# A change to a kernel

A Trainium2 kernel in Tile. Each change is traced through the code before it is run; then its result is given, and at the end why.

## The inputs

From the reference program:

~~~python
kernel_name = 'mk_prb_d2_jaxref_r4_28a8d3'
~~~

The reference program's inputs, by name, type and shape:

~~~text
L0_attn_hidden_states: float32 [4, 512, 512]
L0_attn_position_ids: int32 [4, 512]
L0_attn_q_w: float32 [512, 512]
L0_attn_k_w: float32 [512, 512]
L0_attn_v_w: float32 [512, 512]
L0_attn_o_w: float32 [512, 512]
L0_attn_W1: float32 [32, 16, 16]
L0_attn_b1: float32 [32, 1, 16]
L0_attn_ttt_norm_weight: float32 [32, 16]
L0_attn_ttt_norm_bias: float32 [32, 16]
L0_attn_ttt_lr_weight: float32 [32, 1, 512]
L0_attn_ttt_lr_bias: float32 [32, 1]
L0_attn_learnable_token_idx: float32 [16]
L0_attn_post_norm_weight: float32 [512]
L0_attn_post_norm_bias: float32 [512]
L0_ffn_gate_w: float32 [1408, 512]
L0_ffn_up_w: float32 [1408, 512]
L0_ffn_down_w: float32 [512, 1408]
L0_ffn_gate_s: float32 [1408]
L0_ffn_up_s: float32 [1408]
L0_ffn_down_s: float32 [512]
L1_attn_W_DKV: float32 [512, 128]
L1_attn_b_DKV: float32 [128]
L1_attn_W_UK: float32 [128, 2048]
L1_attn_b_UK: float32 [2048]
L1_attn_W_UV: float32 [128, 2048]
L1_attn_b_UV: float32 [2048]
L1_attn_W_DQ: float32 [512, 384]
L1_attn_b_DQ: float32 [384]
L1_attn_W_UQ: float32 [384, 2048]
L1_attn_b_UQ: float32 [2048]
L1_attn_W_QR: float32 [128, 64]
L1_attn_W_KR: float32 [128, 64]
L1_attn_W_O: float32 [2048, 512]
L1_attn_b_O: float32 [512]
L1_ffn_gate_up_proj: float32 [4, 512, 1024]
L1_ffn_down_proj: float32 [4, 512, 512]
~~~

## The kernel

This version passes the check below.

~~~python
import math
from contextlib import ExitStack
from itertools import chain
import numpy as np
import concourse.bass as bass
import concourse.tile as tile
from concourse import mybir
from concourse.masks import make_identity
from concourse._compat import with_exitstack
F32 = mybir.dt.float32
AF = mybir.ActivationFunctionType
ALU = mybir.AluOpType
AX = mybir.AxisListType
PSUM = bass.MemoryType.PSUM
P = 128
B, L, HS = 4, 512, 512
NT = B * L
NC = HS // P
NH, HD, K = 32, 16, 16
NM = L // K
NG = 16
W2 = NG * HD
CH = 4
CT = CH * K
NCHUNK = NM // CH
CW = B * CT
NS = 8
RW = 2 * 64 + 4
START = 20.0
GAPS, LAST_GAPS = (11.0, 4.0, 8.0), (8.0, 2.0, 3.0)
TTT_EPS = 1e-6
LN_EPS = 1e-5
INTER = 1408
NI = INTER // P
H, D, KVC, QC, RD = 16, 128, 128, 384, 64
HALF = RD // 2
THETA = 10000.0
NHG = 4
HPG = H // NHG
KQ = P - HALF
E, EI = 4, 512
@with_exitstack
def trunk_kernel(ctx: ExitStack, tc: tile.TileContext, a: dict, out: bass.AP):
    nc = tc.nc
    const = ctx.enter_context(tc.tile_pool(name="const", bufs=1))
    def load(pool, name, shape, src=None, eng=None):
        t = pool.tile(shape, F32, tag=name, name=name)
        (eng or nc.sync).dma_start(out=t, in_=a[name] if src is None else src)
        return t
    ident = const.tile([P, P], F32, tag="ident", name="ident")
    make_identity(nc, ident)
    eps_ln = const.tile([P, 1], F32, tag="eps_ln", name="eps_ln")
    nc.vector.memset(eps_ln, LN_EPS)
    dram = ctx.enter_context(tc.tile_pool(name="dram", bufs=1, space=bass.MemoryType.DRAM))
    yd = dram.tile([B, L, HS], F32, tag="yd", name="yd")
    xe_d = dram.tile([2 * NCHUNK, P, NC, E, 32], F32, tag="xe_d", name="xe_d")
    bo = const.tile([P, HS], F32, tag="bo", name="bo")
    eps_ttt = const.tile([P, 1], F32, tag="eps_ttt", name="eps_ttt")
    nc.vector.memset(eps_ttt, TTT_EPS)
    def rows_of(ap, b):
        return ap[b].rearrange("(j e) d -> j e d", e=E)
    with ExitStack() as px:
        one = px.enter_context(tc.tile_pool(name="b_one", bufs=1))
        wk = px.enter_context(tc.tile_pool(name="b_wk", bufs=2))
        ps_pj = px.enter_context(tc.tile_pool(name="b_pspj", bufs=2, space=PSUM))
        ps_ff = px.enter_context(tc.tile_pool(name="b_psff", bufs=2, space=PSUM))
        ps_dn = px.enter_context(tc.tile_pool(name="b_psdn", bufs=1, space=PSUM))
        ps_st = px.enter_context(tc.tile_pool(name="b_psst", bufs=1, space=PSUM))
        quarters = [slice(32 * q, 32 * q + 32) for q in range(4)]
        def mm(out, lhsT, rhs, start=True, stop=True):
            nc.tensor.matmul(out, lhsT=lhsT, rhs=rhs, start=start, stop=stop, skip_group_check=True)
        def psum():
            return ps_pj.tile([P, 512], F32, tag="pj", name="pj")
        xTs, xns = {}, {}
        def load_rows(t, src, ch, u):
            for b2 in range(2):
                nc.sync.dma_start(
                    out=t[b2 * CT : (b2 + 1) * CT, :], in_=src[2 * u + b2, ch * CT : (ch + 1) * CT, :]
                )
        def row_norm(dst, src, nm):
            st = wk.tile([P, 6], F32, tag="ln_st", name=f"ln_st{nm}")
            mv = wk.tile([P, 2], F32, tag="ln_mv", name=f"ln_mv{nm}")
            nc.vector.bn_stats(out=st, in_=src)
            nc.vector.bn_aggr(out=mv, in_=st)
            rs = wk.tile([P, 1], F32, tag="ln_rs", name=f"ln_rs{nm}")
            nc.scalar.activation(rs, mv[:, 1:2], AF.Sqrt, bias=eps_ln, scale=1.0)
            nc.vector.reciprocal(rs, rs)
            nc.vector.tensor_scalar(dst, src, mv[:, 0:1], rs, ALU.subtract, ALU.mult)
        def transposed(src):
            pt = psum().rearrange("p (c t) -> p c t", c=NC)
            for c in range(NC):
                nc.tensor.transpose(pt[:, c, :], src[:, c * P : (c + 1) * P], ident)
            return pt
        def norm_rows(ch):
            for u in range(2):
                xt = wk.tile([P, HS], F32, tag="xt", name=f"xt{ch}_{u}", bufs=4)
                load_rows(xt, a["x"], ch, u)
                row_norm(xt, xt, f"{ch}_{u}")
                xns[ch, u] = xt
        def norm_turn(ch):
            xTs[ch] = wk.tile([P, NC, CW], F32, tag="xT", name=f"xT{ch}", bufs=3)
            for u in range(2):
                nc.scalar.copy(xTs[ch][:, :, u * P : (u + 1) * P], transposed(xns.pop((ch, u))))
                yield 0.6
        norm_rows(0)
        wk_w = load(one, "wk", [P, NC, HS], a["wk"].rearrange("(c p) o -> p c o", p=P))
        wv_w = load(one, "wv", [P, NC, HS], a["wv"].rearrange("(c p) o -> p c o", p=P))
        def by_head(name):
            return a[name].rearrange("(al r) (be bp h d) -> al r be bp h d", al=4, be=4, bp=2, h=2)[:, 0, :, 0]
        row = {nm: wk.tile([P, HS], F32, tag="yf", name=f"row_{nm}", bufs=4)[:1] for nm in ("gamma", "beta", "dsc", "small")}
        rows_small = row["small"][:, : P + K]
        for name in ("gamma", "beta"):
            nc.scalar.dma_start(
                out=row[name].rearrange("o (be al x) -> o be al x", be=NC, al=4),
                in_=by_head(name).rearrange("al be h d -> be al (h d)").unsqueeze(0),
            )
        nc.scalar.dma_start(out=rows_small[:, :P], in_=a["lrb"].rearrange("p o -> o p"))
        nc.scalar.dma_start(out=rows_small[:, P:], in_=a["tok"].unsqueeze(0))
        bones = load(one, "bones", [P, P], eng=nc.scalar)
        m2 = load(one, "m2", [P, 2], eng=nc.scalar)
        gamma_row = wk.tile([P, HS], F32, tag="xr", name="gamma_row")
        gbeta_row = one.tile([P, HS], F32, tag="gbeta_row", name="gbeta_row")
        lrw = load(one, "lrw", [P, NC, P], a["lrw"].rearrange("(c p) m -> p c m", p=P))
        wq_w = load(one, "wq", [P, NC, HS], a["wq"].rearrange("(c p) o -> p c o", p=P))
        one_row = one.tile([1, P], F32, tag="one_row", name="one_row")
        nc.vector.memset(one_row, 1.0)
        def spread_row(dst, src):
            pr = psum()[:, : src.shape[-1]]
            mm(pr, one_row, src)
            nc.vector.tensor_copy(dst, pr)
        spread_row(gamma_row, row["gamma"])
        spread_row(gbeta_row, row["beta"])
        lrb = one.tile([P, P + K], F32, tag="lrb", name="lrb")
        spread_row(lrb, rows_small)
        tok = lrb[:, P:]
        sel8 = one.tile([NS, P], F32, tag="sel8", name="sel8")
        tok8 = one.tile([NS, 2, 4, HD], F32, tag="tok8", name="tok8")
        for h in range(2):
            r = slice(4 * h, 4 * h + 4)
            nc.gpsimd.dma_start(
                out=sel8[r], in_=a["bones"].rearrange("(be h r) p -> h be r p", be=4, h=2)[h, :, 0]
            )
            for j, name in enumerate(("gamma", "b1")):
                nc.gpsimd.dma_start(out=tok8[r, j], in_=by_head(name)[:, :, h].rearrange("al be d -> be al d"))
        w0 = one.tile([P, NC, HD], F32, tag="w0", name="w0")
        for al in range(4):
            for h in range(2):
                src = a["W1"].rearrange("p (be bp h d) -> p be bp h d", be=4, bp=2, h=2)
                p0 = 32 * al + 16 * h
                nc.gpsimd.dma_start(out=w0[p0 : p0 + 16], in_=src[32 * al : 32 * al + 16, :, 0, h, :])
        cmask = load(one, "cmask", [P, 2, K], eng=nc.gpsimd)
        tinv = load(one, "tinv", [P, K], eng=nc.gpsimd)
        by_tok = one.tile([P, 2, 4, HD], F32, tag="by_tok", name="by_tok")
        nc.vector.tensor_mul(gbeta_row, gbeta_row, gamma_row)
        nc.vector.tensor_sub(wv_w, wk_w, wv_w)
        nc.vector.tensor_mul(wv_w, wv_w, gamma_row.unsqueeze(1).to_broadcast([P, NC, HS]))
        lrb_s = one.tile([P, NS, 4], F32, tag="lrb_s", name="lrb_s")
        nc.vector.tensor_copy(lrb_s, lrb[:, :P].rearrange("p (al r) -> p r al", r=32)[:, :NS, :])
        for _ in norm_turn(0):
            pass
        rows_d = [dram.tile([CH, NS, K, B, RW], F32, tag=f"rows{ch}", name=f"rows{ch}") for ch in range(NCHUNK)]
        z_d = [dram.tile([NC * P, B, CT], F32, tag=f"z{ch}", name=f"z{ch}") for ch in range(NCHUNK)]
        k1, q1, rows = {}, {}, {}
        def features(ch, w, got, tag, bufs):
            t = got[ch] = wk.tile([P, NC, CW], F32, tag=tag, name=f"{tag}_{ch}", bufs=bufs)
            for be in range(NC):
                pp = psum()[:, :CW]
                for c in range(NC):
                    mm(pp, w[:, c, be * P : (be + 1) * P], xTs[ch][:, c, :], c == 0, c == NC - 1)
                nc.scalar.copy(t[:, be, :], pp)
                yield 1.72
        def keys(ch):
            return features(ch, wk_w, k1, "k1", 2)
        def queries(ch):
            return features(ch, wq_w, q1, "q1", 3)
        def token_tile(ch, u):
            t = wk.tile([P, NS, RW], F32, tag="rows", name=f"rows_{ch}_{u}")
            view = t.rearrange("p (be h) x -> p be h x", h=2)
            tcols = slice(u * P, (u + 1) * P)
            def split(ap):
                return ap.rearrange("p (be al h d) -> p be al h d", be=NC, al=4, h=2)
            pk = psum()
            for be in range(NC):
                nc.tensor.transpose(pk[:, be * P : (be + 1) * P], k1[ch][:, be, tcols], ident)
            for h in range(2):
                nc.scalar.copy(
                    view[:, :, h, 0:64].rearrange("p be (al d) -> p be al d", d=HD), split(pk)[:, :, :, h, :]
                )
            yield 0.6
            pv = psum()
            for c in range(NC):
                mm(pv, xTs[ch][:, c, tcols], wv_w[:, c, :], c == 0, c == NC - 1)
            for h in range(2):
                nc.vector.tensor_add(
                    view[:, :, h, 64:128].rearrange("p be (al d) -> p be al d", d=HD),
                    split(pv)[:, :, :, h, :],
                    split(gbeta_row)[:, :, :, h, :],
                )
            yield 3.43
            pl = psum()[:, : NS * 4].rearrange("p (s al) -> p s al", s=NS)
            for c in range(NC):
                mm(
                    pl,
                    xTs[ch][:, c, tcols],
                    lrw[:, c, :].rearrange("p (al r) -> p r al", r=32)[:, :NS, :],
                    c == 0,
                    c == NC - 1,
                )
            nc.vector.tensor_add(t[:, :, 128:RW], pl, lrb_s)
            nc.scalar.activation(t[:, :, 128:RW], t[:, :, 128:RW], AF.Sigmoid)
            for b2 in range(2):
                for i in range(CH):
                    p0 = b2 * CT + i * K
                    nc.sync.dma_start(
                        out=rows_d[ch][i, :, :, 2 * u + b2, :].rearrange("s t x -> t s x"), in_=t[p0 : p0 + K]
                    )
            yield 1.0
        def spread(ap):
            return ap.unsqueeze(2).to_broadcast([P, NG, HD])
        def prepare(n):
            ch, i = divmod(n, CH)
            kv = wk.tile([P, B, RW], F32, tag="kv", name=f"kv_{n}", bufs=3)
            nc.sync.dma_start(out=kv, in_=rows_d[ch][i].rearrange("s t b x -> (s t) b x"))
            def at(t, r):
                return t[r].rearrange("p be (b t) -> p b be t", b=B)[:, :, :, i * K : (i + 1) * K]
            sk = wk.tile([P, B, NC, 2, K], F32, tag="sk", name=f"sk_{n}")
            for h in range(2):
                nc.gpsimd.tensor_scalar_mul(sk[:, :, :, h, :], at(k1[ch], slice(0, P)), m2[:, h : h + 1])
            for al, r in enumerate(quarters):
                nc.gpsimd.tensor_copy(
                    wq_bd[r, :, al, HD:].rearrange("p (b be) t -> p b be t", b=B), at(q1[ch], r)
                )
            km = wk.tile([P, B, 4, 2, HD], F32, tag="km", name=f"km_{n}")
            for h in range(2):
                nc.gpsimd.tensor_scalar_mul(
                    km[:, :, :, h, :], kv[:, :, 0:64].rearrange("p b (al d) -> p b al d", d=HD), m2n[:, h : h + 1]
                )
            return dict(
                sk=sk.rearrange("p b be h t -> p (b be) (h t)"), km=km.rearrange("p b al h d -> p (b al) (h d)"), kv=kv
            )
        def weights_out(n):
            flat = wacc.rearrange("p b be d -> p (b be) d")
            for al, r in enumerate(quarters):
                (nc.vector.tensor_copy if al < 2 else nc.scalar.copy)(wq_bd[r, :, al, :HD], flat[r])
            wh = wk.tile([P, NG, 2, HD], F32, tag="wh", name=f"wh_{n}")
            for h in range(2):
                nc.scalar.mul(wh[:, :, h, :], flat, m2[:, h : h + 1])
            return wh.rearrange("p g h d -> p g (h d)")
        def first_product(n, pre):
            pz = ps_st.tile([P, NG, 2 * HD], F32, tag="pz", name=f"pz_{n}")
            mm(pz[:, :, :HD], bones, gsum.rearrange("p b al d -> p (b al) d"), True, False)
            for b in range(B):
                for be, r in enumerate(quarters):
                    mm(
                        pz[r, 4 * b : 4 * b + 4, :],
                        pre["sk"][:, 4 * b + be, :],
                        wq_bd[:, 4 * b + be],
                        False,
                        True,
                    )
            return pz
        def gradient(n, pz, pre):
            z = pz[:, :, :HD]
            s = wk.tile([P, NG], F32, tag="s", name=f"s_{n}")
            nc.vector.tensor_reduce(s, z, AX.X, ALU.add)
            xh = wk.tile([P, NG, HD], F32, tag="xh", name=f"xh_{n}", bufs=1)
            nc.vector.scalar_tensor_tensor(xh, spread(s), -1.0 / HD, z, ALU.mult, ALU.add)
            sq = wk.tile([P, NG, HD], F32, tag="sq", name=f"sq_{n}", bufs=1)
            nc.scalar.activation(sq, xh, AF.Square)
            v = wk.tile([P, NG], F32, tag="v", name=f"v_{n}")
            nc.vector.tensor_reduce(v, sq, AX.X, ALU.add)
            r = wk.tile([P, NG], F32, tag="r", name=f"r_{n}")
            nc.scalar.activation(r, v, AF.Sqrt, bias=eps_ttt, scale=1.0 / HD)
            nc.vector.reciprocal(r, r)
            rl = wk.tile([P, B, 4], F32, tag="rl", name=f"rl_{n}")
            nc.vector.tensor_mul(rl, r.rearrange("p (b al) -> p b al", b=B), pre["kv"][:, :, 128:RW])
            nc.vector.tensor_mul(xh, xh, spread(r))
            pair = wk.tile([P, 2, NG, HD], F32, tag="pair", name=f"pair_{n}", bufs=1)
            def by_batch(ap):
                return ap.rearrange("p (b al) d -> p b (al d)", b=B)
            nc.vector.tensor_mul(
                by_batch(pair[:, 0]),
                by_batch(xh),
                g2.rearrange("p al d -> p (al d)").unsqueeze(1).to_broadcast([P, B, 4 * HD]),
            )
            nc.vector.tensor_add(by_batch(pair[:, 0]), by_batch(pair[:, 0]), pre["kv"][:, :, 64:128])
            nc.vector.tensor_mul(pair[:, 1], pair[:, 0], xh)
            s12 = wk.tile([P, 2, NG], F32, tag="s12", name=f"s12_{n}")
            nc.vector.tensor_reduce(
                s12.rearrange("p k g -> p (k g)"), pair.rearrange("p k g d -> p (k g) d"), AX.X, ALU.add
            )
            u = wk.tile([P, NG, HD], F32, tag="u", name=f"u_{n}", bufs=1)
            nc.vector.scalar_tensor_tensor(u, spread(s12[:, 0, :]), -1.0 / HD, pair[:, 0], ALU.mult, ALU.add)
            nc.vector.tensor_mul(xh, xh, spread(s12[:, 1, :]))
            nc.vector.scalar_tensor_tensor(u, xh, -1.0 / HD, u, ALU.mult, ALU.add)
            g = wk.tile([P, NG, HD], F32, tag="grad", name=f"grad_{n}")
            nc.vector.tensor_mul(g, u, spread(rl.rearrange("p b al -> p (b al)")))
            return g
        def update(n, g, pre):
            for be, r in enumerate(quarters):
                (nc.vector.tensor_copy if be < 2 else nc.scalar.copy)(g_bd[r, :, be, :], g[r])
            for b in range(B):
                for al, r in enumerate(quarters):
                    mm(
                        wacc[r, b].rearrange("p be d -> p (be d)"),
                        pre["km"][:, 4 * b + al, :],
                        g_bd[:, 4 * b + al].rearrange("p be d -> p (be d)"),
                        False,
                        True,
                    )
            flat = gsum.rearrange("p b al d -> p (b al) d")
            nc.vector.scalar_tensor_tensor(flat, g, ntok, flat, ALU.mult, ALU.add)
        zch, zbs = {}, {}
        def queries_out(n, wh):
            po = ps_st.tile([P, NC, 4, K + 1], F32, tag="pso", name=f"pso_{n}")
            for b, r in enumerate(quarters):
                for be in range(NC):
                    mm(po[r, be, :, :K], wh[:, 4 * b + be, :], wq_bd[:, 4 * b + be, :, HD:], be == 0, False)
            return po
        def out_operands(n, g, pz):
            gh = wk.tile([P, NG, 2, HD], F32, tag="gh", name=f"gh_{n}")
            for h in range(2):
                nc.gpsimd.tensor_scalar_mul(gh[:, :, h, :], g, m2[:, h : h + 1])
            for be, r in enumerate(quarters):
                nc.vector.scalar_tensor_tensor(
                    a_bd[r, :, be, :K],
                    pz[r, :, HD:],
                    1.0,
                    mneg[r].unsqueeze(1).to_broadcast([32, NG, K]),
                    ALU.add,
                    ALU.mult,
                )
            return gh
        def emit_out(n, po, gh):
            ch, i = divmod(n, CH)
            for al in range(4):
                for b, r in enumerate(quarters):
                    mm(
                        po[r, :, al, :],
                        gh[:, 4 * b + al].rearrange("p h d -> p (h d)"),
                        a_bd[:, 4 * b + al],
                        False,
                        True,
                    )
            if i == 0:
                zch[ch] = wk.tile([P, NG, CT], F32, tag="zch", name=f"zch_{ch}", bufs=1)
            flat = po.rearrange("p be al t -> p (be al) t")
            nc.vector.tensor_add(zch[ch][:, :, i * K : (i + 1) * K], flat[:, :, :K], spread(bias_o))
            nc.vector.tensor_add(bias_o, bias_o, flat[:, :, K])
            if i == CH - 1:
                dst = z_d[ch].rearrange("(x hd) b t -> hd x b t", hd=32)
                for b, r in enumerate(quarters):
                    nc.sync.dma_start(out=dst[:, :, b, :], in_=zch[ch][r])
                zbs[ch] = wk.tile([P, NC, CW], F32, tag="zb", name=f"zb_{ch}", bufs=1)
                nc.sync.dma_start(out=zbs[ch], in_=z_d[ch].rearrange("(be p) b t -> p be (b t)", p=P))
        gs = load(one, "gs", [P, NI], eng=nc.gpsimd)
        us = load(one, "us", [P, NI], eng=nc.gpsimd)
        dsc = one.tile([P, HS], F32, tag="dsc", name="dsc")
        nc.gpsimd.dma_start(out=row["dsc"], in_=a["dsc"].unsqueeze(0))
        hid, yf = {}, {}
        def gate_up(ch, i):
            if i == 0:
                hid[ch] = wk.tile([P, NI, CW], F32, tag="hid", name=f"hid_{ch}", bufs=1)
            pf = ps_ff.tile([P, 2, CW], F32, tag="pf", name=f"pf_{ch}_{i}")
            for j, nm in enumerate(("wg", "wu")):
                w = wk.tile([P, NC, P], F32, tag=nm, name=f"{nm}_{ch}_{i}")
                nc.sync.dma_start(out=w, in_=a[nm][i])
                for c in range(NC):
                    mm(pf[:, j, :], w[:, c, :], xTs[ch][:, c, :], c == 0, c == NC - 1)
            sg = wk.tile([P, CW], F32, tag="sg", name=f"sg_{ch}_{i}")
            nc.scalar.activation(sg, pf[:, 0, :], AF.Silu, scale=gs[:, i : i + 1])
            nc.vector.scalar_tensor_tensor(
                hid[ch][:, i, :], pf[:, 1, :], us[:, i : i + 1], sg, ALU.mult, ALU.mult
            )
            yield 3.43
        def down(ch, u):
            xr = wk.tile([P, HS], F32, tag="xr", name=f"xr_{ch}_{u}")
            load_rows(xr, a["x"], ch, u)
            pd = ps_dn.tile([P, HS], F32, tag="pd", name=f"pd_{ch}_{u}")
            for i in range(NI):
                w = wk.tile([P, HS], F32, tag="wd", name=f"wd_{ch}_{u}_{i}", bufs=4)
                nc.sync.dma_start(out=w, in_=a["wd"][i * P : (i + 1) * P, :])
                mm(pd, hid[ch][:, i, u * P : (u + 1) * P], w, i == 0, i == NI - 1)
                if i in (3, 7):
                    yield 3.43
            t = wk.tile([P, HS], F32, tag="yf", name=f"yf_{ch}_{u}", bufs=4)
            nc.vector.tensor_mul(t, pd, dsc)
            nc.gpsimd.tensor_add(xr, xr, brow)
            nc.gpsimd.tensor_add(t, t, xr)
            yf[ch, u] = t
            yield 2.57
        ch8 = one.tile([NS, 4, 32], F32, tag="ch8", name="ch8")
        for j, name in enumerate(("gamma", "beta")):
            nc.gpsimd.dma_start(
                out=ch8[4 * j : 4 * j + 4], in_=by_head(name).rearrange("al be h d -> be al (h d)")
            )
        by_ch = one.tile([P, NS], F32, tag="by_ch", name="by_ch")
        gamma_ch, beta_ch = by_ch[:, :NC], by_ch[:, NC:]
        pnw = load(one, "pnw", [P, NC], eng=nc.gpsimd)
        pnb = load(one, "pnb", [P, NC], eng=nc.gpsimd)
        wo = one.tile([P, NC, HS], F32, tag="wo", name="wo")
        ones16 = one.tile([P, P], F32, tag="ones16", name="ones16")
        nc.vector.tensor_scalar_mul(ones16, bones, 1.0 / HD)
        onesd = one.tile([P, P], F32, tag="onesd", name="onesd")
        nc.vector.memset(onesd, 1.0 / HS)
        brow = one.tile([P, HS], F32, tag="brow", name="brow")
        def finish_constants():
            nc.sync.dma_start(out=wo, in_=a["wo"].rearrange("(c p) o -> p c o", p=P))
            spread_row(dsc, row["dsc"])
            pt = psum()[:, :NS]
            nc.tensor.transpose(pt, ch8.rearrange("s al x -> s (al x)"), ident[:NS, :NS])
            nc.vector.tensor_copy(by_ch, pt)
            yield 1.0
            pr = psum()
            for c in range(NC):
                pnb_b = wk.tile([P, P], F32, tag="pnb_b", name=f"pnb_b{c}")
                nc.vector.tensor_copy(pnb_b, pnb[:, c : c + 1].to_broadcast([P, P]))
                mm(pr, pnb_b, wo[:, c, :], c == 0, c == NC - 1)
            nc.vector.tensor_copy(brow, pr)
            for c in range(NC):
                nc.vector.tensor_scalar_mul(wo[:, c, :], wo[:, c, :], pnw[:, c : c + 1])
            yield 3.43
        ones32 = one.tile([P, P], F32, tag="ones32", name="ones32")
        nc.vector.memset(ones32, 1.0 / 32)
        buv16 = one.tile([H, D], F32, tag="buv16", name="buv16")
        nc.gpsimd.dma_start(out=buv16, in_=a["b_UV"].rearrange("(h d) -> h d", d=D))
        buv_b = one.tile([P, H, 32], F32, tag="buv_b", name="buv_b")
        nc.gpsimd.dma_start(out=bo, in_=a["b_O"].unsqueeze(0).to_broadcast([P, HS]))
        def value_bias(hg):
            if hg == 0:
                pt = psum()[:, :H]
                nc.tensor.transpose(pt, buv16, ident[:H, :H])
                nc.vector.tensor_copy(buv_b, pt.unsqueeze(2).to_broadcast([P, H, 32]))
            pb = psum()
            for h, r in enumerate(quarters):
                w = wk.tile([P, HS], F32, tag="wd", name=f"wob_{hg}_{h}", bufs=4)
                nc.sync.dma_start(out=w, in_=a["W_O"][(4 * hg + h) * D : (4 * hg + h + 1) * D, :])
                mm(pb[r], buv_b[:, 4 * hg + h, :], w)
            part = wk.tile([P, HS], F32, tag="xt", name=f"bo_part{hg}", bufs=4)
            nc.vector.tensor_copy(part, pb)
            yield 1.3
            pb = psum()
            mm(pb, ones32, part)
            nc.vector.tensor_add(bo, pb, bo)
            yield 0.86
        def finish(ch):
            zb = zbs.pop(ch)
            sq = wk.tile([P, NC, CW], F32, tag="pn_sq", name=f"pn_sq_{ch}", bufs=1)
            nc.scalar.activation(sq, zb, AF.Square)
            for j in range(2):
                half = zb[:, 2 * j : 2 * j + 2].rearrange("p c t -> p (c t)")
                pv = psum()
                mm(pv, ones16, sq[:, 2 * j : 2 * j + 2].rearrange("p c t -> p (c t)"))
                rs = wk.tile([P, 512], F32, tag="pn_rs", name=f"pn_rs_{ch}_{j}", bufs=1)
                nc.scalar.activation(rs, pv, AF.Sqrt, bias=eps_ttt, scale=1.0)
                nc.vector.reciprocal(rs, rs)
                nc.vector.tensor_mul(half, half, rs)
            for be in range(NC):
                nc.scalar.activation(
                    zb[:, be], zb[:, be], AF.Identity, bias=beta_ch[:, be : be + 1], scale=gamma_ch[:, be : be + 1]
                )
            nc.gpsimd.tensor_add(zb, zb, q1[ch])
            yield 1.72
            pm = psum()[:, :CW]
            for be in range(NC):
                mm(pm, onesd, zb[:, be], be == 0, be == NC - 1)
            nc.vector.tensor_sub(zb, zb, pm.unsqueeze(1).to_broadcast([P, NC, CW]))
            nc.scalar.activation(sq, zb, AF.Square)
            yield 1.72
            pt = psum()
            rt = wk.tile([P, 2], F32, tag="pn_rt", name=f"pn_rt_{ch}")
            for u in range(2):
                for be in range(NC):
                    mm(pt[:, u : u + 1], sq[:, be, u * P : (u + 1) * P], onesd[:, :1], be == 0, be == NC - 1)
            nc.scalar.activation(rt, pt[:, :2], AF.Sqrt, bias=eps_ttt, scale=1.0)
            nc.vector.reciprocal(rt, rt)
            for u in range(2):
                po = psum()
                for be in range(NC):
                    mm(po, zb[:, be, u * P : (u + 1) * P], wo[:, be, :], be == 0, be == NC - 1)
                t = yf.pop((ch, u))
                nc.vector.scalar_tensor_tensor(t, po, rt[:, u : u + 1], t, ALU.mult, ALU.add)
                for b2 in range(2):
                    nc.sync.dma_start(
                        out=yd[2 * u + b2, ch * CT : (ch + 1) * CT, :], in_=t[b2 * CT : (b2 + 1) * CT, :]
                    )
                xt = wk.tile([P, HS], F32, tag="xt", name=f"x1_{ch}_{u}", bufs=4)
                row_norm(xt, t, f"1_{ch}_{u}")
                xns[ch, u] = xt
                yield 4.4
            for u in range(2):
                xs = wk.tile([P, NC, E, 32], F32, tag="xs", name=f"xs_{ch}_{u}")
                nc.scalar.copy(xs, transposed(xns.pop((ch, u))).rearrange("p c (j e) -> p c e j", e=E))
                nc.sync.dma_start(out=xe_d[2 * ch + u], in_=xs)
                yield 0.6
        def between(ch):
            fin = finish(ch - 1) if ch > 0 else iter(())
            for i in range(NI):
                yield from gate_up(ch, i)
                if i == NI - 3:
                    yield from take(fin, 1)
            if ch == 0:
                yield from finish_constants()
            nxt = iter(())
            if ch + 1 < NCHUNK:
                nxt = chain(
                    norm_turn(ch + 1), keys(ch + 1), token_tile(ch + 1, 0), token_tile(ch + 1, 1), queries(ch + 1)
                )
            extra = value_bias(ch - 1) if 1 <= ch <= NHG else iter(())
            for u in range(2):
                dn = down(ch, u)
                for j in range(3):
                    yield from take(nxt, 2)
                    yield from take(dn, 1)
                    yield from take(fin, 1)
            yield from extra
            yield from nxt
            done.add(ch + 1)
            yield from fin
            if ch + 2 < NCHUNK:
                norm_rows(ch + 2)
        def take(it, k):
            for _ in range(k):
                v = next(it, None)
                if v is not None:
                    yield v
        done = {0}
        work = chain(*(between(ch) for ch in range(NCHUNK)))
        due = 0.0
        def fill(us):
            nonlocal due
            due += us
            while due > 0 and (v := next(work, None)) is not None:
                due -= v
        norm_rows(1)
        for _ in chain(keys(0), token_tile(0, 0), token_tile(0, 1), queries(0)):
            pass
        nc.vector.tensor_add(tok, tok, tinv)
        nc.vector.tensor_scalar(tok, tok, 0.0, 1.0 / HD, ALU.max, ALU.mult)
        ntok = one.tile([P, 1], F32, tag="ntok", name="ntok")
        nc.vector.tensor_scalar_mul(ntok, tok[:, K - 1 : K], -1.0)
        m2n = one.tile([P, 2], F32, tag="m2n", name="m2n")
        nc.vector.tensor_scalar_mul(m2n, m2, ntok)
        mneg = one.tile([P, K], F32, tag="mneg", name="mneg")
        nc.vector.tensor_add(mneg, cmask[:, 0, :], cmask[:, 1, :])
        nc.vector.tensor_mul(mneg, mneg, tok)
        pt = psum()[:, :P]
        mm(pt, sel8, tok8.rearrange("s j al d -> s (j al d)"))
        nc.vector.tensor_copy(by_tok.rearrange("p j al d -> p (j al d)"), pt)
        g2, b0 = by_tok[:, 0], by_tok[:, 1]
        nc.vector.tensor_mul(g2, g2, g2)
        def centre(t):
            s = one.tile([P, 4], F32, tag="cen", name="cen")
            nc.vector.tensor_reduce(s, t, AX.X, ALU.add)
            nc.vector.scalar_tensor_tensor(
                t, s.unsqueeze(2).to_broadcast([P, 4, HD]), -1.0 / HD, t, ALU.mult, ALU.add
            )
        centre(w0)
        centre(b0)
        wacc = ps_st.tile([P, B, NC, HD], F32, tag="wacc", name="wacc")
        mm(wacc, ident, w0.unsqueeze(1).to_broadcast([P, B, NC, HD]))
        gsum = one.tile([P, B, 4, HD], F32, tag="gsum", name="gsum")
        nc.vector.tensor_scalar_mul(gsum, b0.unsqueeze(1).to_broadcast([P, B, 4, HD]), 1.0 / HD)
        def zeroed(name, shape):
            t = one.tile(shape, F32, tag=name, name=name)
            nc.gpsimd.memset(t, 0.0)
            return t
        wq_bd = zeroed("wq_bd", [P, NG, 4, 2 * HD])
        g_bd = zeroed("g_bd", [P, NG, 4, HD])
        a_bd = zeroed("a_bd", [P, NG, 4, K + 1])
        for be, r in enumerate(quarters):
            nc.vector.tensor_copy(a_bd[r, :, be, K : K + 1], ntok[r].unsqueeze(1).to_broadcast([32, NG, 1]))
        bias_o = one.tile([P, NG], F32, tag="bias_o", name="bias_o")
        bsel = one.tile([P, 4], F32, tag="bsel", name="bsel")
        nc.vector.tensor_add(
            bsel,
            bones.rearrange("p (be h t) -> p be h t", be=4, h=2)[:, :, 0, 0],
            bones.rearrange("p (be h t) -> p be h t", be=4, h=2)[:, :, 1, 0],
        )
        b0h = one.tile([P, 4, 2, HD], F32, tag="b0h", name="b0h")
        for h in range(2):
            nc.vector.tensor_scalar(b0h[:, :, h, :], b0, m2[:, h : h + 1], 1.0 / HD, ALU.mult, ALU.mult)
        pb = psum()
        for b in range(B):
            for al in range(4):
                mm(
                    pb[quarters[b], :NG].rearrange("p (be al) -> p be al", be=4)[:, :, al],
                    b0h[:, al].rearrange("p h d -> p (h d)"),
                    bsel,
                )
        nc.vector.tensor_copy(bias_o, pb[:, :NG])
        fill(START)
        pre = prepare(0)
        for n in range(NM):
            wh = weights_out(n)
            pz = first_product(n, pre)
            po = queries_out(n, wh)
            g = gradient(n, pz, pre)
            gh = out_operands(n, g, pz)
            gaps = GAPS if n // CH + 1 < NCHUNK else LAST_GAPS
            fill(gaps[0])
            update(n, g, pre)
            fill(gaps[1])
            emit_out(n, po, gh)
            fill(gaps[2])
            if n + 1 < NM:
                while (n + 1) // CH not in done:
                    fill(1.0)
                pre = prepare(n + 1)
        import sys; rest=list(work); print("REST", sum(rest), due, file=sys.stderr)
        for _ in chain(rest, finish(NCHUNK - 1)):
            pass
    ypool = ctx.enter_context(tc.tile_pool(name="ypool", bufs=1, reuse_waits="tile"))
    y = [ypool.tile([P, E, HS], F32, tag=f"y{b}", name=f"y{b}") for b in range(B)]
    lat = ctx.enter_context(tc.tile_pool(name="lat", bufs=1, reuse_waits="tile"))
    ckv = lat.tile([P, B, L], F32, tag="ckv", name="ckv")
    cq = lat.tile([P, QC // P, B, L], F32, tag="cq", name="cq")
    with tc.tile_pool(name="d_one", bufs=1, reuse_waits="tile") as one, tc.tile_pool(
        name="d_wk", bufs=2, reuse_waits="tile"
    ) as wk, tc.tile_pool(name="d_ps", bufs=2, space=PSUM) as psp:
        xe = one.tile([P, 2 * NCHUNK, NC, E, 32], F32, tag="xe", name="xe")
        for k in range(2 * NCHUNK):
            nc.sync.dma_start(out=xe[:, k], in_=xe_d[k])
        wdkv = load(one, "W_DKV", [P, NC, KVC], a["W_DKV"].rearrange("(c p) o -> p c o", p=P), nc.gpsimd)
        wdq = load(one, "W_DQ", [P, NC, QC], a["W_DQ"].rearrange("(c p) o -> p c o", p=P), nc.gpsimd)
        bdkv = load(one, "b_DKV", [P, 1], eng=nc.gpsimd)
        bdq = load(one, "b_DQ", [P, QC // P], eng=nc.gpsimd)
        def weights(e):
            gu = wk.tile([P, NC, 2 * EI], F32, tag="gu", name=f"gu_{e}")
            nc.sync.dma_start(out=gu, in_=a["gu"][e].rearrange("(c p) o -> p c o", p=P))
            dn = wk.tile([P, EI // P, HS], F32, tag="dn", name=f"dn_{e}")
            nc.scalar.dma_start(out=dn, in_=a["dn"][e].rearrange("(c p) o -> p c o", p=P))
            return gu, dn
        def product(e, ps, w, col):
            for c in range(NC):
                nc.tensor.matmul(
                    ps, lhsT=w[:, c, col : col + P], rhs=xe[:, :, c, e, :], start=(c == 0), stop=(c == NC - 1)
                )
        def by_chunk(ap):
            return ap.rearrange("p (k b j) -> p k b j", k=NCHUNK, b=B)
        def by_batch(ap):
            return ap.rearrange("p b (k j) -> p k b j", k=NCHUNK)
        ws = {0: weights(0)}
        for b in range(B):
            nc.sync.dma_start(out=y[b], in_=rows_of(yd, b))
        for e in range(E):
            for m in range(1 + QC // P):
                pl = psp.tile([P, B * P], F32, tag="pl", name=f"lat_{e}_{m}")
                cols = slice(e * P, (e + 1) * P)
                if m == 0:
                    product(e, pl, wdkv, 0)
                    dst, bias = ckv[:, :, cols], bdkv
                else:
                    product(e, pl, wdq, (m - 1) * P)
                    dst, bias = cq[:, m - 1, :, cols], bdq[:, m - 1 : m]
                nc.vector.tensor_scalar_add(by_batch(dst), by_chunk(pl), bias)
        for e in range(E):
            gu, dn = ws.pop(e)
            if e + 1 < E:
                ws[e + 1] = weights(e + 1)
            inter = wk.tile([P, EI // P, B * P], F32, tag="inter", name=f"inter_{e}")
            for i in range(EI // P):
                pg = psp.tile([P, B * P], F32, tag="pg", name=f"epg_{e}_{i}")
                product(e, pg, gu, i * P)
                pu = psp.tile([P, B * P], F32, tag="pu", name=f"epu_{e}_{i}")
                product(e, pu, gu, EI + i * P)
                sg = wk.tile([P, B * P], F32, tag="sg", name=f"esg_{e}_{i}")
                nc.scalar.activation(sg, pg, AF.Silu)
                nc.vector.tensor_mul(
                    by_batch(inter[:, i].rearrange("p (b j) -> p b j", b=B)), by_chunk(pu), by_chunk(sg)
                )
            for b in range(B):
                po = psp.tile([P, HS], F32, tag="po", name=f"epo_{e}_{b}")
                for i in range(EI // P):
                    nc.tensor.matmul(
                        po,
                        lhsT=inter[:, i, b * P : (b + 1) * P],
                        rhs=dn[:, i, :],
                        start=(i == 0),
                        stop=(i == EI // P - 1),
                    )
                nc.vector.tensor_add(y[b][:, e, :], po, y[b][:, e, :])
                nc.gpsimd.tensor_add(y[b][:, e, :], y[b][:, e, :], bo)
    with ExitStack() as px:
        one = px.enter_context(tc.tile_pool(name="e_one", bufs=1))
        wk = px.enter_context(tc.tile_pool(name="e_wk", bufs=2))
        ps_pj = px.enter_context(tc.tile_pool(name="e_pspj", bufs=3, space=PSUM))
        ps_sc = px.enter_context(tc.tile_pool(name="e_pssc", bufs=3, space=PSUM))
        ps_tr = px.enter_context(tc.tile_pool(name="e_pstr", bufs=2, space=PSUM))
        scale = 1.0 / math.sqrt(D)
        trig_k = one.tile([P, L], F32, tag="trig_k", name="trig_k")
        nc.sync.dma_start(out=trig_k[RD:, :], in_=a["trig"])
        trig_q = one.tile([P, L], F32, tag="trig_q", name="trig_q")
        nc.vector.tensor_scalar_mul(trig_q[RD:, :], trig_k[RD:, :], scale)
        wqr = load(one, "W_QR", [P, RD])
        wkr = load(one, "W_KR", [P, RD])
        def head_bias(name, wr):
            bias = load(one, name, [P, H])
            pb = ps_pj.tile([P, L], F32, tag="pj", name=f"pb_{name}")
            nc.tensor.matmul(pb[RD:, :H], lhsT=wr, rhs=bias, start=True, stop=True)
            nc.vector.tensor_copy(bias[RD:, :], pb[RD:, :H])
            return bias
        buk = head_bias("b_UK", wkr)
        buq = head_bias("b_UQ", wqr)
        nc.vector.tensor_scalar_mul(buq[:RD, :], buq[:RD, :], scale)
        lv = one.tile([P, B, E, KVC], F32, tag="lv", name="lv")
        for b in range(B):
            pt = ps_tr.tile([P, E, P], F32, tag="tr", name=f"lv_tr_{b}")
            for e in range(E):
                nc.tensor.transpose(pt[:, e, :], ckv[:, b, e * P : (e + 1) * P], ident)
            nc.scalar.copy(lv[:, b], pt)
        def turned(w, nm):
            pt = ps_tr.tile([P, HPG, P], F32, tag="tr", name=f"ptw_{nm}")
            for h in range(HPG):
                nc.tensor.transpose(pt[:, h, :], w[:, h, :], ident)
            t = wk.tile([P, HPG, P], F32, tag="wt", name=f"wt_{nm}")
            nc.scalar.copy(t, pt)
            return t
        def group_weights(hg):
            c = slice(hg * HPG * D, (hg + 1) * HPG * D)
            def loaded(name, src, bufs=2):
                t = wk.tile([P, HPG, src.shape[-1] // HPG], F32, tag=name, name=f"{name}_{hg}", bufs=bufs)
                nc.sync.dma_start(out=t, in_=src.rearrange("p (h d) -> p h d", h=HPG))
                return t
            def fold(w, wr, nm):
                wt = turned(w, f"{nm}_{hg}")
                pw = ps_pj.tile([P, HPG, RD], F32, tag="pj", name=f"pw_{nm}_{hg}")
                for h in range(HPG):
                    nc.tensor.matmul(pw[:, h, :], lhsT=wt[:, h, :], rhs=wr, start=True, stop=True)
                nc.scalar.copy(w[:, :, RD:], pw)
            uk = loaded("uk", a["W_UK"][:, c])
            uq = [loaded(f"uq{i}", a["W_UQ"][i * P : (i + 1) * P, c]) for i in range(QC // P)]
            uv = loaded("uv", a["W_UV"][:, c], bufs=1)
            ow = wk.tile([P, HPG, HS], F32, tag="ow", name=f"ow_{hg}", bufs=1)
            nc.sync.dma_start(out=ow, in_=a["W_O"][c, :].rearrange("(h p) o -> p h o", p=P))
            fold(uk, wkr, "uk")
            for i in range(QC // P):
                fold(uq[i], wqr, f"uq{i}")
            uvt = turned(uv, f"uv_{hg}")
            vo = wk.tile([P, HPG, HS], F32, tag="vo", name=f"vo_{hg}")
            for h in range(HPG):
                pv = ps_pj.tile([P, HS], F32, tag="pj", name=f"pvo_{hg}_{h}")
                nc.tensor.matmul(pv, lhsT=uvt[:, h, :], rhs=ow[:, h, :], start=True, stop=True)
                nc.scalar.copy(vo[:, h, :], pv)
            return dict(uk=uk, uq=uq, vo=vo)
        def rotate(t, ps, bias, trig, nm):
            mid = RD + HALF
            t1 = wk.tile([P, L], F32, tag="t1", name=f"t1_{nm}")
            nc.vector.scalar_tensor_tensor(
                t1[RD:mid, :], ps[RD:mid, :], bias[RD:mid, :], trig[RD:mid, :], ALU.add, ALU.mult
            )
            t2 = wk.tile([P, L], F32, tag="t2", name=f"t2_{nm}")
            nc.vector.scalar_tensor_tensor(
                t2[RD:mid, :], ps[mid:, :], bias[mid:, :], trig[mid:, :], ALU.add, ALU.mult
            )
            nc.vector.tensor_sub(t[RD:mid, :], t1[RD:mid, :], t2[RD:mid, :])
        def queries_keys(hg, b, h, w):
            nm = f"{hg}_{b}_{h}"
            hh = hg * HPG + h
            kT = wk.tile([P, L], F32, tag="kT", name=f"kT_{nm}")
            pk = ps_pj.tile([P, L], F32, tag="pj", name=f"pk_{nm}")
            nc.tensor.matmul(pk, lhsT=w["uk"][:, h, :], rhs=ckv[:, b, :], start=True, stop=True)
            nc.scalar.activation(kT[:RD, :], pk[:RD, :], AF.Identity, bias=buk[:RD, hh : hh + 1], scale=1.0)
            rotate(kT, pk, buk[:, hh : hh + 1], trig_k, f"k{nm}")
            qT = wk.tile([P, L], F32, tag="qT", name=f"qT_{nm}")
            pq = ps_pj.tile([P, L], F32, tag="pj", name=f"pq_{nm}")
            nq = QC // P
            for i in range(nq):
                nc.tensor.matmul(
                    pq, lhsT=w["uq"][i][:, h, :], rhs=cq[:, i, b, :], start=(i == 0), stop=(i == nq - 1)
                )
            nc.scalar.activation(qT[:RD, :], pq[:RD, :], AF.Identity, bias=buq[:RD, hh : hh + 1], scale=scale)
            rotate(qT, pq, buq[:, hh : hh + 1], trig_q, f"q{nm}")
            return qT, kT
        def softmax(qT, kT, nm):
            pr = wk.tile([P, E, L], F32, tag="pr", name=f"prob_{nm}")
            for i in range(E):
                ps = ps_sc.tile([P, L], F32, tag="sc", name=f"sc_{nm}_{i}")
                nc.tensor.matmul(ps, lhsT=qT[:KQ, i * P : (i + 1) * P], rhs=kT[:KQ, :], start=True, stop=True)
                mx = wk.tile([P, 1], F32, tag="mx", name=f"mx_{nm}_{i}", bufs=4)
                nc.vector.tensor_reduce(mx, ps, AX.X, ALU.max, negate=True)
                sm = wk.tile([P, 1], F32, tag="sm", name=f"sm_{nm}_{i}", bufs=4)
                nc.scalar.activation(pr[:, i, :], ps, AF.Exp, bias=mx, scale=1.0, accum_out=sm)
                nc.vector.reciprocal(sm, sm)
                nc.vector.tensor_scalar_mul(pr[:, i, :], pr[:, i, :], sm)
            return pr
        def context(pr, b, ctxT, h, nm):
            prT = wk.tile([P, E, L], F32, tag="prT", name=f"prT_{nm}")
            for i in range(E):
                pt = ps_tr.tile([P, E, P], F32, tag="tr", name=f"tr_{nm}_{i}")
                for k in range(E):
                    nc.tensor.transpose(pt[:, k, :], pr[:, i, k * P : (k + 1) * P], ident)
                nc.scalar.copy(prT[:, :, i * P : (i + 1) * P], pt)
            pc = ps_pj.tile([P, L], F32, tag="pj", name=f"pc_{nm}")
            for k in range(E):
                nc.tensor.matmul(
                    pc, lhsT=lv[:, b, k, :], rhs=prT[:, k, :], start=(k == 0), stop=(k == E - 1)
                )
            nc.vector.tensor_copy(ctxT[:, h, :], pc)
        def project_out(hg, b, w, ctxT):
            for e in range(E):
                po = ps_pj.tile([P, HS], F32, tag="pj", name=f"po_{hg}_{b}_{e}")
                for h in range(HPG):
                    nc.tensor.matmul(
                        po,
                        lhsT=ctxT[:, h, e * P : (e + 1) * P],
                        rhs=w["vo"][:, h, :],
                        start=(h == 0),
                        stop=(h == HPG - 1),
                    )
                nc.vector.tensor_add(y[b][:, e, :], po, y[b][:, e, :])
            if hg == NHG - 1:
                nc.sync.dma_start(out=rows_of(out, b), in_=y[b])
        units = [(hg, b, h) for hg in range(NHG) for b in range(B) for h in range(HPG)]
        ws, cs, qk, probs = {}, {}, {}, {}
        ws[0] = group_weights(0)
        for i in range(len(units) + 2):
            if i < len(units):
                hg, b, h = units[i]
                if h == 0:
                    if b == 1 and hg + 1 < NHG:
                        ws[hg + 1] = group_weights(hg + 1)
                    cs[hg, b] = wk.tile([P, HPG, L], F32, tag="ctxT", name=f"ctxT_{hg}_{b}")
                qk[i] = queries_keys(hg, b, h, ws[hg])
            if 0 <= i - 1 < len(units):
                probs[i - 1] = softmax(*qk.pop(i - 1), f"{i - 1}")
            if i >= 2:
                hg, b, h = units[i - 2]
                context(probs.pop(i - 2), b, cs[hg, b], h, f"{i - 2}")
                if h == HPG - 1:
                    project_out(hg, b, ws[hg], cs[hg, b])
def _constants():
    p = np.arange(P)
    b2, t = (p // 16) % 2, p % 16
    i = np.arange(K)
    same = b2[:, None] == np.arange(2)[None, :]
    causal = t[:, None] <= i[None, :]
    inv_freq = np.float32(1.0) / np.float32(THETA) ** (np.arange(0, RD, 2, dtype=np.float32) / np.float32(RD))
    pos = np.arange(L).reshape(L // E, E).T.reshape(-1).astype(np.float32)
    ang = inv_freq.astype(np.float32)[:, None] * pos[None, :]
    return {
        "m2": same.astype(np.float32),
        "bones": (p[:, None] // 16 == p[None, :] // 16).astype(np.float32),
        "cmask": -(same[:, :, None] & causal[:, None, :]).astype(np.float32),
        "tinv": np.tile((np.float32(1.0) / (i + 1).astype(np.float32))[None], (P, 1)),
        "trig": np.concatenate([np.cos(ang), np.sin(ang)]).astype(np.float32),
    }
def _layout(inp):
    p = np.arange(P)
    q, r16 = p // 32, p % 16
    hg, bp, h2 = np.meshgrid(np.arange(4), np.arange(2), np.arange(2), indexing="ij")
    head = hg.reshape(-1)[None, :] * 8 + q[:, None] * 2 + h2.reshape(-1)[None, :]
    w1 = inp["L0_attn_W1"][head, r16[:, None]].reshape(P, W2)
    b1 = inp["L0_attn_b1"][head, 0].reshape(P, W2)
    gamma = inp["L0_attn_ttt_norm_weight"][head].reshape(P, W2)
    beta = inp["L0_attn_ttt_norm_bias"][head].reshape(P, W2)
    rep = p % 8
    lr_head = (rep // 2) * 8 + q * 2 + rep % 2
    perm = np.concatenate([np.arange(RD, D), np.arange(RD)])
    cols = (np.arange(H)[:, None] * D + perm[None, :]).reshape(-1)
    def by_part(v):
        return v.reshape(-1, P).T
    def tiles(w):
        return w.reshape(NI, P, NC, P).transpose(0, 3, 2, 1)
    return {
        "x": inp["L0_attn_hidden_states"],
        "wq": inp["L0_attn_q_w"].T,
        "wk": inp["L0_attn_k_w"].T,
        "wv": inp["L0_attn_v_w"].T,
        "wo": inp["L0_attn_o_w"].T,
        "W1": w1,
        "b1": b1,
        "gamma": gamma,
        "beta": beta,
        "lrw": inp["L0_attn_ttt_lr_weight"][lr_head, 0].T,
        "lrb": inp["L0_attn_ttt_lr_bias"][lr_head],
        "tok": inp["L0_attn_learnable_token_idx"],
        "pnw": by_part(inp["L0_attn_post_norm_weight"]),
        "pnb": by_part(inp["L0_attn_post_norm_bias"]),
        "wg": tiles(inp["L0_ffn_gate_w"]),
        "wu": tiles(inp["L0_ffn_up_w"]),
        "wd": inp["L0_ffn_down_w"].T,
        "gs": by_part(inp["L0_ffn_gate_s"]),
        "us": by_part(inp["L0_ffn_up_s"]),
        "dsc": inp["L0_ffn_down_s"],
        "W_DKV": inp["L1_attn_W_DKV"],
        "b_DKV": inp["L1_attn_b_DKV"].reshape(P, 1),
        "W_UK": inp["L1_attn_W_UK"][:, cols],
        "b_UK": by_part(inp["L1_attn_b_UK"][cols]),
        "W_UV": inp["L1_attn_W_UV"],
        "b_UV": inp["L1_attn_b_UV"],
        "W_DQ": inp["L1_attn_W_DQ"],
        "b_DQ": by_part(inp["L1_attn_b_DQ"]),
        "W_UQ": inp["L1_attn_W_UQ"][:, cols],
        "b_UQ": by_part(inp["L1_attn_b_UQ"][cols]),
        "W_QR": inp["L1_attn_W_QR"][perm],
        "W_KR": inp["L1_attn_W_KR"][perm],
        "W_O": inp["L1_attn_W_O"],
        "b_O": inp["L1_attn_b_O"],
        "gu": inp["L1_ffn_gate_up_proj"],
        "dn": inp["L1_ffn_down_proj"],
    }
def kernel(**inputs):
    import concourse.bacc as _bacc
    from concourse.bass_utils import run_bass_kernel_spmd as _run
    nc = _bacc.Bacc("TRN2", target_bir_lowering=False, num_devices=1)
    given = {k: np.asarray(v) for k, v in inputs.items()}
    arrays, args = {}, {}
    for name, v in {**_layout(given), **_constants()}.items():
        v = np.ascontiguousarray(v)
        arrays[f"in_{name}"] = v
        args[name] = nc.dram_tensor(f"in_{name}", v.shape, mybir.dt.from_np(v.dtype), kind="ExternalInput").ap()
    out = nc.dram_tensor("out_0", (B, L, HS), F32, kind="ExternalOutput").ap()
    with tile.TileContext(nc) as tc:
        trunk_kernel(tc, args, out)
    r = _run(nc, [arrays], core_ids=[0])
    return r.results[0]["out_0"]
~~~

## The check

Each version is built for the chip and then run in the instruction-level simulator with its race detector on. The run must end, and the outputs must be finite and agree with the reference within bounds. A version can fail by a data race, a semaphore race, a deadlock, NaN or inf, wrong values, a read of memory that it has not written, or a refusal by the build. The simulator fills memory that was never written with NaN and refuses most reads of bytes that still belong to an earlier tile. Tile gives a tile its slot at its first write; tiles of one tag take their slots in the order in which the code first writes them, while other ready work may be reordered; a deadlock over slots is found when the kernel is built. The race detector takes semaphore waits and drains, with what follows from them, as order. Queue order serves between TensorE's matmuls and transposes, except in the row-tile case below; on another engine it does not order a compute instruction's write after an earlier compute instruction's read, whatever the distance. It also counts as data races, when nothing orders them, two engines on one PSUM bank and 32-partition quadrant, reads included; two matmuls from different row tiles of one tiling mode into one bank and quadrant; and two Pool instructions in which different Q7 cores both read or both write the same 16 partitions, the cores being counted from each operand's start partition. A wait on an engine's compute instruction covers its earlier compute instructions. Most reads of SBUF or PSUM bytes last written under another tensor's name are refused, padding included.

## Change 1, to the kernel above

~~~diff
--- before.py
+++ after.py
@@ -501,12 +501,14 @@
                     yield from take(fin, 1)
             if ch == 0:
                 yield from finish_constants()
+            extra = value_bias(ch - 1) if 1 <= ch <= NHG else iter(())
             nxt = iter(())
             if ch + 1 < NCHUNK:
                 nxt = chain(
                     norm_turn(ch + 1), keys(ch + 1), token_tile(ch + 1, 0), token_tile(ch + 1, 1), queries(ch + 1)
                 )
-            extra = value_bias(ch - 1) if 1 <= ch <= NHG else iter(())
+            else:
+                yield from fin
             for u in range(2):
                 dn = down(ch, u)
                 for j in range(3):
@@ -607,8 +609,8 @@
                 while (n + 1) // CH not in done:
                     fill(1.0)
                 pre = prepare(n + 1)
-        import sys; rest=list(work); print("REST", sum(rest), due, file=sys.stderr)
-        for _ in chain(rest, finish(NCHUNK - 1)):
+        fin = finish(NCHUNK - 1)
+        for _ in chain(take(fin, 2), work, fin):
             pass
     ypool = ctx.enter_context(tc.tile_pool(name="ypool", bufs=1, reuse_waits="tile"))
     y = [ypool.tile([P, E, HS], F32, tag=f"y{b}", name=f"y{b}") for b in range(B)]
~~~

### Trace

1. Hunks in order.
 - `between`: `extra = value_bias(...)` moves above `nxt`.
 - `between`: a new `else: yield from fin` for the last `ch`. It affects when `finish(6)` emits, with tags `zb`, `pn_sq`, `pn_rs`, `pj`, `yf`, `xt`, `xs`.
 - Tail: the print and `list(work)` go. `fin = finish(NCHUNK - 1)` is advanced by two yields, then `work` drains, then `fin` finishes.

2. The move of `extra`. `value_bias` is a generator, so calling it emits nothing. It is still drained by `yield from extra` after the down loop, and for `ch` 0, 5, 6, 7 it is empty. Emission is the same.

3. The `else`. NM = 32, CH = 4, NCHUNK = 8, so it runs only at `ch` = 7, where `nxt` stays `iter(())`. `fin` there is `finish(6)`, already advanced once at `i == NI - 3` (i = 8). Of its six yields (1.72, 1.72, 4.4, 4.4, 0.6, 0.6) five remain. They need `yf[6, u]`, stored by `down(6, u)` in `between(6)`, which has ended. In the down loop `take(fin, 1)` then meets an exhausted generator: `next(it, None)` gives None and nothing is yielded.

4. Is `finish(6)` complete when the tail starts `finish(7)`? Both use `pn_sq` with bufs=1, so an interleaving where tile 7 is first written while tile 6 still has later readers deserves a count. Work costs:
 - `gate_up`: 11 × 3.43 = 37.73.
 - `nxt`: 1.2 + 6.88 + 10.06 + 6.88 = 25.02.
 - Two downs: 18.86. `fin`: 13.44. Constants: 4.43. `value_bias`: 2.16.
 - So `between(0)` = 86.04, 1 to 4 = 97.21 each, 5 and 6 = 95.05 each. The sum before `between(7)` is 664.98.

5. Budget. START 20 plus 28 steps of 23 gives 664 after n = 27. Earlier boundaries: 112 against 86.04 after n = 3, 480 against 474.88 after n = 19, 572 against 569.93 after n = 23, so the `while` adds nothing there. After n = 27 the last yield reaches 664.98 with `done` lacking 7, so one `fill(1.0)` resumes it. The budget is then 665 and `gate_up(7, 0)` has been pulled.

6. The last chunk adds 13 a step. At `emit_out(31)` the budget is 665 + 39 + 10 = 714. Work in `between(7)`: nine gate tiles to 695.85, first fin yield 697.57, two more gates 704.43, then fin 706.15, 710.55, 714.95. So 714.95 has been reached, and both `u` trips reading `zb_6` are emitted before `zbs[7]` is first written. The last `fill(3.0)` raises the budget to 717: fin 715.55, 716.15, then resumption ends `finish(6)` and `down(7, 0)` reaches 719.58. The question of step 4 closes: all of `finish(6)` precedes `finish(7)`.

7. First trips of `finish(7)`. `zbs.pop(7)` exists, set at `emit_out(31)` since i = 3. `q1[7]` comes from `queries(7)` in `between(6)`, with no later `q1` tile. The first two yields do not touch `yf`; that pop follows the third resumption, after `work` has drained and `down(7, 1)` has stored `yf[7, 1]`. No KeyError arises.

8. Could `down` paused with `pd` open conflict? `pd` is in `ps_dn`, while `finish` uses `pj` tiles from `ps_pj`, so the PSUM tiles differ. The Trainium skill says a `first_mm` clears its own 2 KiB bank only, so `pd`'s partial sum survives the products of `finish(7)`. No `pj` tile is held across a yield of `finish`: `pv`, `pm`, `pt`, `po` are each consumed first. `pd_7_1` starts only after `pd_7_0` is read into `t`.

9. Rings of SBUF tags. `yf` has 4: `yf_6_*` finish before `yf_7_0` is written. `xt` has 4 and no `norm_rows` remains; `x1_6_*` are consumed before `x1_7_*`. `pn_rt`, `xs`, `xr` have 2 each and gain no extra live tile. `sq` of chunk 7 stays live across `down`, which never requests `pn_sq`.

10. Engine legality and neighbours. No instruction is new. On Pool, `tensor_add(zb, zb, q1[ch])` now precedes `down`'s `tensor_add(xr, xr, brow)`; all start at partition 0, and the operands are separate tiles. Dependencies through tiles are still tracked.

11. Outputs: `yd` and `xe_d[14]`, `xe_d[15]` are still written, by the final `fin` in the chain, before the later phase loads them. The local name `fin` in the outer function does not touch the one inside `between`.

12. The riskiest change is starting `finish(7)` ahead of `work`, closed by the count in step 6, 716.15 against 717, and by the `yield from fin` line. The margin is thin, but it is fixed by constants. A pass is expected.

Verdict before the run: it passes the check (chance of passing: 94 in 100).

### Result

The version passed the check. It also gave the right result on a Trainium2 chip.

## Why change 1 passed

A near version deadlocked:

~~~text
DeadlockException: Deadlock detected!
Tile zb_7_8197 (needed by I-8198, InstDMACopy from kernel.py::355) is waiting for a slot of tag 'zb' of pool 'b_wk' (bufs=1); all of that tag's slots are held by zb_6_7401.
If the tiles on a line above must be live at the same time, raise bufs= for their tag or give some of them another tag.
  line 914, in kernel: with tile.TileContext(nc) as tc:
~~~

From that version to this one:

~~~diff
--- before.py
+++ after.py
@@ -502,4 +502,5 @@
             if ch == 0:
                 yield from finish_constants()
+            extra = value_bias(ch - 1) if 1 <= ch <= NHG else iter(())
             nxt = iter(())
             if ch + 1 < NCHUNK:
@@ -507,5 +508,6 @@
                     norm_turn(ch + 1), keys(ch + 1), token_tile(ch + 1, 0), token_tile(ch + 1, 1), queries(ch + 1)
                 )
-            extra = value_bias(ch - 1) if 1 <= ch <= NHG else iter(())
+            else:
+                yield from fin
             for u in range(2):
                 dn = down(ch, u)
~~~

The weak place is the tail. It now emits the first two pieces of `finish(7)` before draining `work`, while `zb` has bufs=1 and `pj` tiles are first written in code order. With `yield from fin`, recounting the `fill` yields puts the last `zb_6` read, the second `u` trip, at 714.95. It is emitted before `emit_out(31)` asks for `zb_7` at budget 714. `fill(3.0)` then ends `finish(6)`.

The near version lacks that `else`. After the gates at 704.43 it alternates `down` and `fin`: 707.86, 709.58, 713.01, 717.41. That covers only the first `u` trip, and a budget of 717 pulls nothing more. So `zb_7` is asked for while a later read of `zb_6` is unemitted, and by the message the slot is "held by zb_6_7401".

The rest of the cycle is likely, since the message does not name it. The `pv` of `finish(7)` needs `zb_7`, and the `po` that frees `zb_6` comes after it in `pj` order. The opening kernel also asked for `zb_7` early by this count, but `list(work)` ended `finish(6)` before `finish(7)`. The deciding rules, a slot given at a tile's first write and first writes of one tag in code order, come from the stated check, and the values from the code.

The trace in hindsight. Step 6 decided it, together with step 4's question whether all of `finish(6)` precedes `finish(7)`. Recounted: 664.98 before `between(7)`, budget 665 after the `while`, 714 at `emit_out(31)`, 714.95 at the second `u` trip, and 716.15 against 717 at the end. All agree. The near run confirms that the order of `finish(6)` against `zb_7` and `finish(7)` is where this change could break. Step 4 named `pn_sq` as the shared buffer, and step 6 turned to `zb`, which step 1 had only listed; the trace did not spell out the `pj` order that would close a cycle.

To carry over. When a generator's start is moved ahead of remaining filler work, count the yields to see whether the previous instance has emitted its last read of every bufs=1 tile. Check too that tags shared by both instances are first written in an order that lets that tile go.
